# A change to a kernel

A Trainium2 kernel in raw Bass. Each change is traced through the code before it is run; then its result is given, and at the end why.

## The inputs

From the reference program:

~~~python
kernel_name = 'mk_adj_ffn_d1_adj_r2_77c9ef'
~~~

The reference program's inputs, by name, type and shape:

~~~text
x: float32 [10000, 128]
adj: float32 [10000, 10000]
L0_gnn_item_feat: float32 [10000, 128]
L0_gnn_W_item: float32 [128, 128]
L0_gnn_b_item: float32 [128]
L0_gnn_W_user: float32 [128, 128]
L0_gnn_b_user: float32 [128]
L0_ffn_W_gat: float32 [128, 16]
L0_ffn_att_src: float32 [4, 4]
L0_ffn_att_dst: float32 [4, 4]
L0_ffn_b_gat: float32 [16]
L0_ffn_ln_gamma: float32 [16]
L0_ffn_ln_beta: float32 [16]
L0_ffn_W1: float32 [4, 128, 256]
L0_ffn_b1: float32 [4, 256]
L0_ffn_W2: float32 [4, 256, 128]
L0_ffn_b2: float32 [4, 128]
L0_ffn_edge_index: int32 [2, 524288]
~~~

## The kernel

This version passes the check below. Parts that the changes do not touch are left out, as marked.

~~~python
from contextlib import ExitStack
import concourse.bass as bass
from concourse import mybir
ALU = mybir.AluOpType
ACT = mybir.ActivationFunctionType
F32 = mybir.dt.float32
BF16 = mybir.dt.bfloat16
I32 = mybir.dt.int32
AX_X = mybir.AxisListType.X
P = 128
SRC_BITS = 14
LO_BITS = 7
BIG = float(2.0 ** 100)
# ... lines 14 to 17 left out
def center(v, link, agg, bias, squares, col, blocks):
    _, _, width = agg.shape
    link(v.tensor_tensor(agg, agg, bias[:, :].unsqueeze(1).broadcast_to([P, blocks, width]), ALU.add))
# ... lines 21 to 57 left out
def adj_ffn_kernel(nc, x, adj, item_feat, W_item, b_item, W_user, b_user, W_gat, att_src, att_dst, b_gat,
                   ln_gamma, ln_beta, W1, b1, W2, b2, edge_index, out):
    N, D = x.shape
# ... lines 61 to 74 left out
    LOADS = [5] * 6 + [4] * 12
    assert sum(LOADS) == KT
    LOFF = [sum(LOADS[:c]) for c in range(len(LOADS))]
    NLD = len(LOADS)
    LW = max(LOADS) * 32
    CHUNKS = LOADS
    assert sum(CHUNKS) == KT
    COFF = [sum(CHUNKS[:c]) for c in range(len(CHUNKS))]
    NCH = len(CHUNKS)
    PER = NCH // NLD
# ... lines 85 to 87 left out
    assert NLD % NRAW == 0 and NCH % NT == 0
    EC = E // P
    HC = EC // 2
    VH = 736
    VC = 2 * VH
    UC = 480
    NBLK = NB * BATCH // P
# ... lines 95 to 99 left out
    NTRI = BATCH // P * TPB // TRI
    ROWS_AS = NTRI * PARTS * HEADS
    TINY = float(2.0 ** -126)
    OUT_OF_LIST = 131072
    EMPTY = 200 << SRC_BITS
    HIST_FROM = 11
    HIST_N = 22
# ... lines 107 to 117 stand in the diff
    lanes_dram = nc.dram_tensor("edge_lanes", [NBLK, CAP], BF16).ap()
    with ExitStack() as ctx:
        def sb(name, shape, dt=F32):
            return ctx.enter_context(nc.sbuf_tensor(name, shape, dt))
        def pb(name, shape, dt=F32):
            return ctx.enter_context(nc.psum_tensor(name, shape, dt))
        ident = sb("ident", [P, P])
        identb = sb("identb", [P, P], BF16)
        ones = sb("ones", [P, P])
        iota_lane = sb("iota_lane", [P, P], BF16)
        lane_col = sb("lane_col", [P, 1])
        iota_blk = sb("iota_blk", [P, NBLK])
# ... lines 130 to 132 left out
        left_count = sb("left_count", [P, 1], I32)
        source = sb("source", [P, NBLK * TPB], I32)
# ... lines 135 to 137 left out
        slot = hsb("slot", [P, UC], I32)
        pay = hsb("pay", [P, UC], I32)
# ... lines 140 to 147 left out
        def psem(name):
            return prep.enter_context(nc.semaphore(name))
        edge_x = psb("edge_x", [P, HC], I32)
        edge_y = psb("edge_y", [P, HC], I32)
        bufA = psb("bufA", [P, HC], I32)
        bufB = psb("bufB", [P, HC], I32)
        bufC = psb("bufC", [P, HC], I32)
        valid = psb("valid", [P, VC], I32)
        codeB = psb("codeB", [P, VC], I32)
# ... lines 157 to 168 left out
        both = psb("both", [P, PAIRS])
        hist_ps = prep.enter_context(nc.psum_tensor("hist_ps", [NBLK, P], F32))
        base_ps = prep.enter_context(nc.psum_tensor("base_ps", [P, NBLK], F32))
        s_ld = psem("edges_loaded")
        s_free = psem("edge_buffers_free")
        s_ldy = psem("second_destinations_loaded")
        s_ldx = psem("second_sources_loaded")
        s_const = psem("constants_ready")
        s_prep = psem("prep_step")
        s_hot = psem("onehots_ready")
        s_side = psem("lane_sides_ready")
        s_cum = psem("running_counts_read")
        s_step = psem("counts_parted")
# ... lines 182 to 192 stand in the diff
            def step(ins, width=0):
                n[0] += 1
                ins.then_inc(s_prep, 1)
                yield 0.1 + width / 960.0
                dve.wait_ge(s_prep, n[0])
            def compact(key, shift, length, spare, marks, kept):
                for bit in compact_stages(length):
# ... lines 200 to 204 left out
                    if not last:
                        yield from step(v.scalar_tensor_tensor(out=spare[:, nxt:length], in0=marks[:, nxt:length],
                                                               scalar=0.0, in1=shift[:, nxt:length],
                                                               op0=ALU.is_equal, op1=ALU.mult), length - nxt)
                        if length - bit > nxt:
                            yield from step(v.copy_predicated(spare[:, nxt:length - bit], marks[:, nxt + bit:length],
                                                              shift[:, nxt + bit:length]), length - nxt - bit)
                    yield from step(v.copy_predicated(key[:, 0:m], marks[:, bit:bit + m], key[:, bit:bit + m]), m)
                    spare, shift = shift, spare
            invalid, holes = bufA[:, :].bitcast(F32), bufB[:, :].bitcast(F32)
            for h, (code, src) in enumerate(((edge_x, edge_y), (edge_y, edge_x))):
# ... lines 216 to 219 left out
                yield from step(v.tensor_scalar(invalid, code[:, :], float(N), None, ALU.is_ge), HC / 2)
                yield from step(v.tensor_tensor_scan(holes, invalid, invalid, 0.0, ALU.add, ALU.max), HC)
                yield from step(v.scalar_tensor_tensor(out=bufC[:, :], in0=invalid, scalar=0.0, in1=holes,
                                                       op0=ALU.is_equal, op1=ALU.mult), HC)
                yield from step(v.tensor_scalar(nval[:, h:h + 1], holes[:, HC - 1:HC], -1.0, float(HC),
                                                ALU.mult, ALU.add))
                yield from step(v.tensor_scalar(code[:, :], code[:, :], SRC_BITS, None, ALU.logical_shift_left), HC / 2)
                if h == 1:
                    dve.wait_ge(s_ldx, 16)
                yield from step(v.tensor_scalar(src[:, :], src[:, :], float(N - 1), None, ALU.min), HC / 2)
                yield from step(v.tensor_tensor(code[:, :], code[:, :], src[:, :], ALU.bitwise_or), HC)
                if h == 0:
                    v.nop().then_inc(s_free, 1)
                yield from compact(code[:, :], bufC[:, :], HC, bufB[:, :], bufA[:, :], VH)
                yield from step(v.tensor_copy(valid[:, h * VH:(h + 1) * VH], code[:, 0:VH]), VH / 2)
                if h == 0:
                    v.nop().then_inc(s_free, 1)
            dve.wait_ge(s_const, 1)
            dst_i, work, live_i, clamped_i, loose_i = (t[:, 0:VC] for t in (bufA, bufB, bufC, edge_x, edge_y))
# ... lines 239 to 243 left out
            yield from step(v.scalar_tensor_tensor(out=clamped, in0=work, scalar=float(N - 1), in1=live,
                                                   op0=ALU.is_ge, op1=ALU.mult), VC)
            yield from step(v.scalar_tensor_tensor(out=loose, in0=work, scalar=float(N - 1), in1=live,
                                                   op0=ALU.is_lt, op1=ALU.mult), VC)
            yield from step(v.tensor_scalar(dst_i, valid[:, :], SRC_BITS, None, ALU.logical_shift_right), VC / 2)
            yield from step(v.tensor_scalar(dst_i, dst_i, float(N), None, ALU.min), VC / 2)
# ... lines 250 to 253 left out
            yield from step(v.scalar_tensor_tensor(out=blk_edge[:, :], in0=clamped, scalar=float(P), in1=work,
                                                   op0=ALU.mult, op1=ALU.add), VC)
            yield from step(v.memset(side_lane[:, 0, 0, :], 0.0))
            yield from step(v.memset(hot_blk[:, 0, 0, :], 0.0))
            v.nop().then_inc(s_z, 1)
            fixed, holes2, shift2, marks2 = dst_i.bitcast(F32), work.bitcast(F32), live_i, clamped_i
            yield from step(v.tensor_scalar(fixed, loose, 0.0, None, ALU.is_equal), VC / 2)
            yield from step(v.tensor_tensor_scan(holes2, fixed, fixed, 0.0, ALU.add, ALU.max), VC)
            yield from step(v.tensor_tensor(shift2, loose, holes2, ALU.mult), VC)
            yield from step(v.tensor_scalar(nval[:, 2:3], holes2[:, VC - 1:VC], -1.0, float(VC), ALU.mult, ALU.add))
            yield from compact(codeB[:, :], shift2, VC, dst_i, marks2, UC)
# ... lines 265 to 271 stand in the diff
            yield from step(v.tensor_scalar(c[6], short, SRC_BITS + LO_BITS, None, ALU.logical_shift_right), UC / 2)
            yield from step(v.tensor_scalar(c[6], c[6], float(NBLK - 1), None, ALU.min), UC / 2)
            yield from step(v.tensor_scalar(live2, iota_col[:, 0:UC], nval[:, 2:3], None, ALU.is_lt), UC / 2)
# ... lines 275 to 289 stand in the diff
            yield from step(v.tensor_scalar(second, second, float(SHARE), None, ALU.mult))
            v.nop().then_inc(s_tot, 1)
            yield "bases"
            dve.wait_ge(s_base, 1)
            yield from step(v.tensor_scalar(base[:, :], base_ps[:, :], float(MOST), None, ALU.min))
# ... lines 295 to 304 stand in the diff
            yield from step(v.scalar_tensor_tensor(out=rank, in0=rank, scalar=float(SHARE), in1=same,
                                                   op0=ALU.mult, op1=ALU.subtract), UC)
            yield from step(v.tensor_tensor(rank, rank, keep, ALU.mult), UC)
            yield from step(v.tensor_tensor(rank, rank, same, ALU.add), UC)
            yield from step(v.scalar_tensor_tensor(out=keep, in0=rank, scalar=float(CAP), in1=live2,
                                                   op0=ALU.is_le, op1=ALU.mult), UC)
            yield from step(v.tensor_tensor_scan(count, live2, keep, 0.0, ALU.add, ALU.subtract), UC)
            yield from step(v.scalar_tensor_tensor(out=same, in0=blk_of, scalar=float(CAP), in1=rank,
                                                   op0=ALU.mult, op1=ALU.add), UC)
            yield from step(v.tensor_scalar(same, same, float(-(P * CAP + 1 + OUT_OF_LIST)), None, ALU.add), UC / 2)
            yield from step(v.tensor_tensor(same, same, keep, ALU.mult), UC)
            yield from step(v.tensor_scalar(slot[:, :], same, float(OUT_OF_LIST), None, ALU.add), UC / 2)
            v.nop().then_inc(s_slot, 1)
            yield from step(v.tensor_scalar(nval[:, 0:2], nval[:, 0:2], float(-VH), 0.0, ALU.add, ALU.max))
            yield from step(v.tensor_scalar(nval[:, 2:3], nval[:, 2:3], float(-UC), 0.0, ALU.add, ALU.max))
# ... lines 320 to 332 stand in the diff
        with setup:
            def ssb(name, shape, dt=F32):
                return setup.enter_context(nc.sbuf_tensor(name, shape, dt))
            def sem(name):
                return setup.enter_context(nc.semaphore(name))
            items = ssb("items", [P, KT, D])
            items_rest = ssb("items_rest", [RES, D])
            items_t = ssb("items_t", [P, 2, 4, P])
# ... lines 341 to 347 left out
            empties = ssb("empties", [P, NBLK * TPB], I32)
# ... lines 349 to 363 left out
            def _(sp):
                sp.dma_start(edge_x[:, :], e_halves[1, 0]).then_inc(s_ld, 16)
                sp.dma_start(edge_y[:, :], e_halves[0, 0]).then_inc(s_ld, 16)
# ... lines 367 to 382 left out
            def _(pool):
# ... lines 384 to 386 left out
                nc.gpsimd.iota(iota_blk[:, :], [[1, NBLK]], base=P, channel_multiplier=0,
# ... lines 388 to 394 left out
                nc.gpsimd.memset(ones[:, :], 1.0).then_inc(s_pool, 1)
# ... lines 396 to 401 left out
                nc.gpsimd.affine_select(out=tri[:, :], in_=ones[:, :], compare_op=ALU.is_gt, fill=0.0, base=0,
                                        pattern=[[1, P]], channel_multiplier=-1).then_inc(s_pool, 1)
                pool.wait_ge(s_pool, 12)
                pool.nop().then_inc(s_const, 1)
# ... lines 406 to 414 left out
                pool.dma_start(edge_y[:, :], e_halves[1, 1]).then_inc(s_ldy, 16)
# ... lines 416 to 480 left out
            def _(dve):
                n = [0]
                v = nc.vector
                def link(ins):
                    n[0] += 1
                    ins.then_inc(s_dve, 1)
# ... lines 487 to 492 left out
                run_prep(prep_chain, 40.0)
# ... lines 494 to 497 left out
        with one:
            def osb(name, shape, dt=F32):
                return one.enter_context(nc.sbuf_tensor(name, shape, dt))
            def sem(name):
                return one.enter_context(nc.semaphore(name))
# ... lines 503 to 514 left out
            y = osb("y", [P, 4, D])
            yT = osb("yT", [P, BATCH])
            rows = osb("rows", [P, 2, 4, ROW])
            ignored = osb("ignored", [P, 2, 4, D], BF16)
            eps_col = osb("eps_col", [P, 1])
            total = osb("total", [P, 2, 4])
            minus = osb("minus", [P, 2, 4])
            spread = osb("spread", [P, 2, 4])
# ... lines 523 to 530 stand in the diff
            y_ps = one.enter_context(nc.psum_tensor("y_ps", [P, 4, P], F32))
            row_ps = one.enter_context(nc.psum_tensor("row_ps", [P, 4, ROW], F32))
            s_raw = [sem(f"adj_loaded{k}") for k in range(NRAW)]
            s_turn = sem("adj_turned")
            s_mm = sem("chunk_multiplied")
            s_rawr = sem("rest_loaded")
            s_turnr = sem("rest_turned")
            s_mmr = sem("rest_multiplied")
# ... lines 539 to 548 left out
            s_relu = sem("relu_done")
            s_rt = sem("r_turned")
            s_x1 = sem("x1_ready")
            s_y = sem("y_ready")
            s_yt = sem("y_turned")
            s_ytc = sem("yT_copied")
            s_row = sem("rows_projected")
            s_rowc = sem("rows_copied")
# ... lines 557 to 562 stand in the diff
            s_lists = sem("lists_loaded")
            s_rows2 = sem("lane_rows_ready")
            s_lanes = sem("lane_rows_stored")
            s_past = sem("waits_passed")
            def wait(eng, s, value):
                if not isinstance(value, int) or value > 0:
                    eng.wait_ge(s, value)
            def wait_alone(eng, s, value):
                wait(eng, s, value)
                if not isinstance(value, int):
                    eng.nop().then_inc(s_past, 1)
            def batches(eng, body, tail=None):
                for i in range(3):
                    body(i, i % 2)
                with eng.Fori(0, (NB - 4) // 2) as k:
# ... lines 578 to 580 left out
                if tail is not None:
# ... lines 582 to 604 left out
            def _(pool):
# ... lines 606 to 608 left out
                for j in range(UC):
# ... lines 610 to 612 left out
                pool.wait_ge(s_scat, 16 * UC)
# ... lines 614 to 620 left out
            def _(sp):
                def body(i, par):
                    last = isinstance(i, int) and i == NB - 1
                    n_rows = LAST_ROWS if last else BATCH
                    u0 = i * BATCH
                    def rows_of(t, n, i):
                        at = i * BATCH
                        return t[at:at + n, :] if isinstance(at, int) else t[bass.ds(at, n), :]
                    if isinstance(i, int) and i == 0:
                        sp.wait_ge(s_zero, 1)
                    wait_alone(sp, s_x1, i - 1)
                    whole_x, over_x = divmod(n_rows, P)
                    sp.dma_start(xt[:, par, 0:whole_x, :],
                                 rows_of(x, whole_x * P, i).rearrange("(t p) f -> p t f", p=P)).then_inc(s_x[par], 16)
                    if over_x:
                        sp.dma_start(xt[0:over_x, par, whole_x, :], x[u0 + whole_x * P:u0 + n_rows, :]
                                     ).then_inc(s_x[par], 16)
                    wait_alone(sp, s_turnr, i)
                    load_rows(sp, i, raw_rest[:, :, 0:RES], slice(KT * P, NI), s_rawr)
                    for c in range(NLD):
                        load_span(sp, i, c, (0, 1))
                batches(sp, body)
            @block.tensor
            def _(pe):
# ... lines 645 to 672 left out
                def body(i, par, hist=None):
                    first = isinstance(i, int) and i == 0
                    cols = LAST_COLS if isinstance(i, int) and i == NB - 1 else BATCH
                    wait(pe, s_relu, i - 1)
                    pe.wait_ge(s_turnr, i + 1)
                    nc.tensor.matmul(acc[par][:, 0:cols], h_rest[:, :], turned_rest[0:RES, 0:cols // 32, :], start=True, stop=False,
                                     skip_group_check=True).then_inc(s_mmr, 1)
                    for c, nb in enumerate(CHUNKS):
                        pe.wait_ge(s_turn, i * NCH + c + 1)
                        t = turned[:, c % NT, 0:GR * 32 * nb].rearrange("p (g b r) -> p g b r", g=GR, b=nb)
                        for b in range(nb):
                            mm = nc.tensor.matmul(acc[par][:, 0:cols], h_items[:, COFF[c] + b, :], t[:, 0:cols // 32, b, :],
                                                  start=False, stop=False, skip_group_check=True)
                        mm.then_inc(s_mm, 1)
                        if hist is not None:
                            histogram(*hist, c)
                        if c == 2 and not first:
                            turn_r(i)
                        if c == 5:
                            pe.wait_ge(s_u, i + 1)
                            wait(pe, s_utc, i)
                            for k in range(4):
                                mm = nc.tensor.transpose(u_ps[:, k, :], u[:, k, :], ident[:, :])
                            mm.then_inc(s_ut, 1)
                        if c == 12 and not first:
                            turn_y(i)
                        if c == 14 and not first:
                            project(i)
                    pe.wait_ge(s_utc, i + 1)
                    nc.tensor.matmul(acc[par][:, 0:cols], w_userT[:, :], uT[:, 0:cols], start=False, stop=True,
                                     skip_group_check=True).then_inc(s_wu, 1)
# ... lines 704 to 709 left out
                with pe.Fori(0, (BASE_AFTER - 2) // 2) as k:
# ... lines 711 to 714 left out
                with pe.Fori(0, (HIST_FROM - 1 - BASE_AFTER) // 2) as k:
                    body(k * 2 + BASE_AFTER + 1, 1)
                    body(k * 2 + BASE_AFTER + 2, 0)
# ... lines 718 to 720 left out
                for i in range(HIST_FROM, NB):
                    body(i, i % 2, ((i - HIST_FROM) * HIST_N, HIST_N if i < NB - 1 else HIST_LAST))
                pe.wait_ge(s_left, 1)
                nc.tensor.matmul(base_ps[:, 0:1], ones[:, :], nval[:, 4:5], start=True, stop=True).then_inc(s_leftp, 1)
# ... lines 725 to 728 left out
            def _(act):
                def relu(i, par):
                    act.wait_ge(s_wu, i)
                    wait(act, s_rt, i - 1)
                    nc.scalar.activation(rT[:, :], acc[par][:, :], ACT.Relu, bias=bias_user[:, 0:1]).then_inc(s_relu, 1)
                def deviate(src, which, value):
                    for k in range(4):
                        ins = nc.scalar.activation(ignored[:, 0, k, :], src[:, k, :], ACT.Identity,
                                                   accum_out=total[:, which, k:k + 1])
                    ins.then_inc(s_sum, 1)
                    wait_alone(act, s_sum, value)
                    nc.scalar.activation(minus[:, which, :], total[:, which, :], ACT.Copy, scale=-1.0 / D
                                         ).then_inc(s_mean, 1)
                    wait_alone(act, s_mean, value)
                    for k in range(4):
                        ins = nc.scalar.activation(ignored[:, 1, k, :], src[:, k, :], ACT.Square,
                                                   bias=minus[:, which, k:k + 1],
                                                   accum_out=spread[:, which, k:k + 1])
                    ins.then_inc(s_sq, 1)
                    wait_alone(act, s_sq, value)
                    nc.scalar.activation(dev[:, which, :], spread[:, which, :], ACT.Sqrt, bias=eps_col[:, :],
                                         scale=1.0 / D).then_inc(s_dev, 1)
                def normalize(dst, src, which, value):
                    act.wait_ge(s_inv, value)
                    for k in range(4):
                        ins = nc.scalar.activation(dst[:, k, :], src[:, k, :], ACT.Identity,
                                                   bias=shift[:, which, k:k + 1], scale=rdev[:, which, k:k + 1])
                    return ins
# ... lines 757 to 774 left out
                def sides(i, c):
                    if c < 0:
                        i, c = i - 1, c + NCH
                    if not isinstance(i, int) or i < HIST_FROM:
                        return
                    g0, n = (i - HIST_FROM) * HIST_N, HIST_N if i < NB - 1 else HIST_LAST
                    for g in range(g0 + c * n // NCH, g0 + (c + 1) * n // NCH):
                        act.wait_ge(s_hist, max(g - NSIDE, -1) + 3)
                        for j in range(HG):
# ... lines 784 to 791 stand in the diff
                    if first:
                        act.wait_ge(s_zero, 1)
                    for c in range(0, 3):
                        load(i, c)
                    act.wait_ge(s_x[par], half(i, par) * 16 + 16 + (16 if isinstance(i, int) and i == NB - 1 else 0))
                    deviate(xt[:, par, :, :], 0, 1 if first else i * 2)
                    for c in range(3, 5):
                        load(i, c)
                    if not first:
                        relu(i, 1 - par)
                    load(i, 5)
                    normalize(u, xt[:, par, :, :], 0, 1 if first else i * 2).then_inc(s_u, 1)
                    for c in range(6, 9):
                        load(i, c)
                    act.wait_ge(s_ut, i + 1)
                    wait(act, s_wu, i)
                    nc.scalar.activation(uT[:, :], u_ps[:, :, :], ACT.Copy).then_inc(s_utc, 1)
                    load(i, 9)
                    if not first:
                        act.wait_ge(s_x1, i)
                        deviate(x1[:, 1 - par, :, :], 1, i * 2 + 1)
                    for c in range(10, 13):
                        load(i, c)
                    if not first:
                        normalize(y, x1[:, 1 - par, :, :], 1, i * 2 + 1).then_inc(s_y, 1)
                        act.dma_start(dram_rows(x1_dram, i), x1[:, 1 - par, :, :]).then_inc(s_x1st[1 - par], 16)
                    for c in range(13, 16):
                        load(i, c)
                    if not first:
                        turn_out(i)
                    for c in range(16, 18):
                        load(i, c)
                    if not first:
                        rows_out(i, 1 - par)
                def tail(i, par):
                    for c in range(SIDE_LAG):
                        sides(i, c - SIDE_LAG)
                    relu(i, 1)
                    act.wait_ge(s_x1, i)
                    deviate(x1[:, 1, :, :], 1, i * 2)
                    normalize(y, x1[:, 1, :, :], 1, i * 2).then_inc(s_y, 1)
                    act.dma_start(dram_rows(x1_dram, i), x1[:, 1, :, :]).then_inc(s_x1st[1], 16)
                    turn_out(i)
                    rows_out(i, 1)
                    for k in range(2):
# ... lines 837 to 847 stand in the diff
                tail(NB, 0)
            @block.vector
            def _(dve):
                v = nc.vector
                at = [0, 0]
                def link(ins):
                    at[1] += 1
                    ins.then_inc(s_dve, 1)
# ... lines 856 to 864 left out
                    dve.wait_ge(s_x[par], half(i - 1, par) * 16 + 16 + (16 if isinstance(i, int) and i == NB else 0))
                    v.tensor_tensor(x1[:, par, :, :], r_ps[:, :, :], xt[:, par, :, :], ALU.add).then_inc(s_x1, 1)
                def onehots(g0, n, c):
                    for idx in range(c * n // NCH, (c + 1) * n // NCH):
                        dve.wait_ge(s_hist, g0 + idx + 1 if not isinstance(g0 + idx, int) or g0 + idx else 2)
                        for j in range(HG):
                            at_e = (g0 + idx) * HG + j
                            edge = blk_edge[:, at_e:at_e + 1] if isinstance(at_e, int) else blk_edge[:, bass.ds(at_e, 1)]
# ... lines 873 to 881 stand in the diff
                    last = isinstance(i, int) and i == NB - 1
                    if first:
                        v.memset(xt[:, :, :, :], 0.0)
                        v.memset(eps_col[:, :], LN_EPS)
                        v.memset(raw_rest[:, :, :], 0.0).then_inc(s_zero, 1)
                    wait(dve, s_mmr, i)
                    dve.wait_ge(s_rawr, (i + 1) * 16 + (16 if last else 0))
                    v.transpose(turned_rest[:, :, :].rearrange("p g r -> p (g r)"),
                                raw_rest[:, :, :].rearrange("p g r -> p (g r)")).then_inc(s_turnr, 1)
                    for c, nb in enumerate(CHUNKS):
                        n = (LAST_COLS if last else BATCH) * nb
                        wait(dve, s_mm, i * NCH + c - NT + 1)
                        ld, piece = divmod(c, PER)
                        if piece == 0:
                            extra = 64 * (ld // NRAW + 1) if last else 0
                            dve.wait_ge(s_raw[ld % NRAW], (i * (NLD // NRAW) + ld // NRAW + 1) * 64 + extra)
                        groups = n // (32 * nb)
                        span = raw[:, ld % NRAW, 0:GR * 32 * LOADS[ld]].rearrange("p (g w) -> p g w", g=GR)
                        v.transpose(turned[:, c % NT, 0:n].rearrange("p (g w) -> p g w", g=groups),
                                    span[:, 0:groups, piece * nb * 32:(piece + 1) * nb * 32]).then_inc(s_turn, 1)
# ... lines 902 to 908 stand in the diff
                            add_x(i, 1 - par)
                        if c == 10 and not first:
                            invert(1, i * 2 + 1)
                def tail(i, par):
                    at[0], at[1] = (NB - 1) * 2 + 1, 0
                    add_x(i, 1)
                    invert(1, i * 2)
# ... lines 916 to 922 left out
                    dve.wait_ge(s_leftp, 1)
                    v.tensor_copy(left_count[:, :], base_ps[:, 0:1])
                    dve.wait_ge(s_cum, 1)
                    v.tensor_tensor(stepped[:, 1:P], sided[:, 1:P], sided[:, 0:P - 1], ALU.subtract
                                    ).then_inc(s_step, 1)
                    v.tensor_tensor(stepped[:, 0:1], sided[:, 0:1], sided[:, P - 1:P], ALU.add).then_inc(s_step, 1)
                    dve.wait_ge(s_clamp, 1)
# ... lines 930 to 937 stand in the diff
                    body(k * 2 + HIST_FROM + 1, 0, (k * (2 * HIST_N) + HIST_N, HIST_N))
                body(NB - 1, 1, ((NB - 1 - HIST_FROM) * HIST_N, HIST_LAST))
                tail(NB, 0)
        prep.close()
        pass_one.close()
        UB = BATCH // P
        UT = UB * TPB
# ... lines 945 to 951 left out
        NX = 4
# ... lines 953 to 960 left out
        assert NB % PAIR == 0
        two = ExitStack()
        with two:
            def tsb(name, shape, dt=F32):
                return two.enter_context(nc.sbuf_tensor(name, shape, dt))
            def sem(name):
                return two.enter_context(nc.semaphore(name))
# ... lines 968 to 1283 left out
            def _(act):
# ... lines 1285 to 1313 left out
                def mask(i, k):
# ... lines 1315 to 1318 left out
                    nc.scalar.activation(maskT[:, i % 2, k * TP8:(k + 1) * TP8, :], hotT[:, i % 2, k * TP8:(k + 1) * TP8, :],
                                         ACT.Copy, bias=-BIG, scale=BIG).then_inc(s_mask, 1)
                def gelu(i, f):
# ... lines 1322 to 1325 left out
                    nc.scalar.activation(hidden[:, i % NHB, f, 0:cols_of(i)], hid_ps[:, 0:cols_of(i)], ACT.Gelu,
                                         bias=b1_sb[:, e, k:k + 1]).then_inc(s_gelu, 1)
                def body(i):
# ... lines 1329 to 1344 left out
                    if group is not None:
# ... lines 1346 to 1365 left out
                    if coming is not None:
# ... lines 1367 to 1378 left out
            def _(dve):
                v = nc.vector
                steps = [0]
                def link(ins):
                    steps[0] += 1
                    ins.then_inc(s_dve, 1)
# ... lines 1385 to 1398 left out
                def hots(i):
                    dve.wait_ge(s_bc[i % 2], (i // 2 + 1) * 16)
                    v.tensor_scalar(hotT[:, i % 2, :, :].rearrange("q t p -> q (t p)"), lane_bc[:, i % 2, :],
                                    lane_col[:, 0:1], None, ALU.is_equal).then_inc(s_hotT, 1)
# ... lines 1403 to 1432 left out
                def sums(i):
# ... lines 1434 to 1438 left out
                    v.nop().then_inc(s_nd, 1)
                    dve.wait_ge(s_dve, steps[0])
                def maxima(i, tri):
                    dve.wait_ge(s_mask, i * NTP + (tri * TRI + TRI - 1) // TP8 + 1)
                    for h in range(HEADS):
                        n = i * MX + tri * HEADS + h
                        dve.wait_ge(s_as, n + 1)
                        v.tensor_tensor_reduce(
                            out=junk[:, h, :], in0=as_ps[n % NAS][:, 0:TRI * P],
                            in1=maskT[:, i % 2, tri * TRI:(tri + 1) * TRI, :].rearrange("q t p -> q (t p)"),
                            scale=1.0, scalar=-BIG, op0=ALU.add, op1=ALU.max,
                            accum_out=mx[:, tri // 2, tri % 2, h:h + 1]).then_inc(s_mx, 1)
# ... lines 1451 to 1500 left out
                def combine(i, b):
# ... lines 1502 to 1504 left out
                    for e in range(EXP):
                        ins = v.scalar_tensor_tensor(out=x1u[:, i % NX, b, :], in0=bank_of(i * UB + b)[:, e, :],
                                                     scalar=gate[:, i % PAIR * UB + b, e:e + 1], in1=x1u[:, i % NX, b, :],
                                                     op0=ALU.mult, op1=ALU.add)
                        if e < EXP - 1:
                            link(ins)
                        else:
                            ins.then_inc(s_comb, 1)
# ... lines 1513 to 1515 left out
                link(v.tensor_scalar(no_clamp[:, :], clamp_count[:, :], 0.0, -BIG, ALU.is_equal, ALU.mult))
# ... lines 1517 to 1522 left out
                def constants():
# ... lines 1524 to 1532 left out
                    link(v.nop())
# ... lines 1534 to 1539 left out
                def body(i):
# ... lines 1541 to 1553 left out
                    if group is not None:
# ... lines 1555 to 1564 left out
                    if group is not None:
# ... lines 1566 to 1576 left out
                    if behind:
                        sums(i - 1)
# ... lines 1579 to 1582 left out
                    if coming is not None:
# ... lines 1584 to 1594 left out
        with every:
# ... lines 1596 to 1599 left out
            def sem(name):
                return every.enter_context(nc.semaphore(name))
            all_src = gsb("all_src", [P, EC], I32)
            all_dst = gsb("all_dst", [P, EC], I32)
            col_src = gsb("col_src", [P, 1], I32)
# ... lines 1605 to 1663 left out
            def wait_alone(eng, s, value):
                eng.wait_ge(s, value)
                eng.nop().then_inc(s_past, 1)
            def each_block(eng, body):
                with eng.Fori(0, FULL) as b:
# ... lines 1669 to 1688 left out
                    def body(b, n):
                        sp.wait_ge(s_gfree, b + 1)
                        yb = yT_dram[b // 4] if isinstance(b, int) else yT_dram[bass.ds(b // 4, 1)].rearrange(
                            "a p c -> p (a c)")
                        at = (b % 4) * P
                        yb = yb[:, at:at + P] if isinstance(b, int) else yb[:, bass.ds(at, P)]
                        sp.dma_start(gy[:, :], yb).then_inc(s_gyx, 16)
                        sp.dma_start(gx1[0:n, :], lanes_of(x1_dram, b, n)).then_inc(s_gyx, 16)
                    each_block(sp, body)
            @block.gpsimd
            def _(pool):
                left = pool.value_load(left_count[0:1, 0:1], min_val=0, max_val=E)
                with pool.If(left > 0):
                    nc.gpsimd.iota(node_id[:, :], [[P, NBLK]], base=0, channel_multiplier=1,
                                   allow_small_or_imprecise_dtypes=True).then_inc(s_gid, 1)
                    with pool.Fori(0, ALL_COLS) as k:
# ... lines 1705 to 1709 left out
            def _(pe):
                left = pe.value_load(left_count[0:1, 0:1], min_val=0, max_val=E)
                with pe.If(left > 0):
                    with pe.Fori(0, ALL_COLS) as k:
                        pe.wait_ge(s_gdiag, k + 1)
                        nc.tensor.matmul(wide_ps[:, :, :], ones[:, :], diag[:, 0:HEADS, :], start=True, stop=True)
                        nc.tensor.matmul(dst_ps[:, :], ones[:, :], diag[:, HEADS, :], start=True, stop=True
                                         ).then_inc(s_gwide, 1)
                        with pe.Fori(0, NBLK) as b:
# ... lines 1719 to 1730 left out
                    def body(b, n):
                        pe.wait_ge(s_gyx, (b + 1) * 32)
                        for f in range(EXP * HALF_FF):
                            e, k = divmod(f, HALF_FF)
                            mm = nc.tensor.matmul(ghid_ps[f // 4][:, f % 4, :], gw1[:, e, k * P:(k + 1) * P], gy[:, :],
                                                  start=(f % 4 == 0), stop=True, skip_group_check=True)
                        mm.then_inc(s_ghm, 1)
                        pe.wait_ge(s_gha, b + 1)
                        nc.tensor.matmul(gout_ps[:, :, :], ones[0:1, :], gb2[:, :], start=True, stop=False,
                                         skip_group_check=True)
                        for e in range(EXP):
                            for k in range(HALF_FF):
                                mm = nc.tensor.matmul(gout_ps[:, e, :], ghid[:, e * HALF_FF + k, :], gw2[:, e, k, :],
                                                      start=False, stop=(k == HALF_FF - 1), skip_group_check=True)
                        mm.then_inc(s_gex, 1)
                    each_block(pe, body)
            @block.scalar
            def _(act):
                left = act.value_load(left_count[0:1, 0:1], min_val=0, max_val=E)
                with act.If(left > 0):
                    with act.Fori(0, ALL_COLS) as k:
                        with act.Fori(0, NBLK) as b:
# ... lines 1753 to 1758 left out
                    def body(b, n):
                        act.wait_ge(s_ghm, b + 1)
                        for f in range(EXP * HALF_FF):
                            e, k = divmod(f, HALF_FF)
                            ins = nc.scalar.activation(ghid[:, f, :], ghid_ps[f // 4][:, f % 4, :], ACT.Gelu,
                                                       bias=gb1[:, e, k:k + 1])
                        ins.then_inc(s_gha, 1)
                        act.wait_ge(s_gsq, b + 1)
                        nc.scalar.activation(gcol[:, 3, :], gcol[:, 2, :], ACT.Sqrt).then_inc(s_gsd, 1)
                        act.wait_ge(s_gge, b + 1)
                        nc.scalar.activation(gexps[:, :, :], gcmp[:, :, :], ACT.Exp).then_inc(s_ggd, 1)
                        act.wait_ge(s_gcols, b + 1)
                        act.dma_start(lanes_of(out, b, n), gx1[0:n, :]).then_inc(s_gout, 16)
# ... lines 1772 to 1774 left out
            def _(dve):
                v = nc.vector
                at = [0, 0]
                def link(ins):
                    at[1] += 1
                    ins.then_inc(s_dve, 1)
                    dve.wait_ge(s_dve, at[0] + at[1])
                left = dve.value_load(left_count[0:1, 0:1], min_val=0, max_val=E)
                with dve.If(left > 0):
                    dve.wait_ge(s_gin, 16 * G_LOADS)
                    dve.wait_ge(s_gid, 1)
                    link(v.tensor_scalar(all_src[:, :], all_src[:, :], float(N - 1), None, ALU.min))
# ... lines 1787 to 1794 left out
                    with dve.Fori(0, ALL_COLS) as k:
# ... lines 1796 to 1802 left out
                        v.nop().then_inc(s_gdiag, 1)
# ... lines 1804 to 1806 left out
                        v.nop().then_inc(s_past, 1)
                        assert at[1] == COL_LINKS
                        with dve.Fori(0, NBLK) as b:
# ... lines 1810 to 1837 left out
                    assert GOT == BLK_LINKS, GOT
                    AFTER = ALL_COLS * (COL_LINKS + NBLK * BLK_LINKS) + SETUP
                    v.memset(gx1[:, :], 0.0).then_inc(s_gfree, 1)
                    def body(b, n):
                        at[0], at[1] = b * G_TAIL_LINKS + AFTER, 0
                        sums = run_sum[:, b:b + 1, :] if isinstance(b, int) else run_sum[:, bass.ds(b, 1), :]
                        link(v.tensor_scalar(gexps[:, :, :], sums[:, :, HE:ND], 1e-16, None, ALU.add))
                        link(v.reciprocal(gexps[:, :, :], gexps[:, :, :]))
                        h4 = "p b (h k) -> p b h k"
                        link(v.tensor_tensor(gagg[:, :, :].rearrange(h4, h=HEADS), sums[:, :, 0:HE].rearrange(h4, h=HEADS),
                                             gexps[:, :, :].unsqueeze(3).broadcast_to([P, 1, HEADS, EXP]), ALU.mult))
                        center(v, link, gagg[:, :, :], gbg, gsq, gcol, 1).then_inc(s_gsq, 1)
                        dve.wait_ge(s_gsd, b + 1)
                        rank_scores(v, link, gagg[:, :, :], ggamma, gbeta, gcol, gscore, gorder, gcmp, 1
                                    ).then_inc(s_gge, 1)
                        dve.wait_ge(s_ggd, b + 1)
                        link(share_gates(v, link, gorder, gexps, gcol, ggate[:, :, :], 1))
                        dve.wait_ge(s_gyx, (b + 1) * 32)
                        dve.wait_ge(s_gex, b + 1)
                        for e in range(EXP):
                            ins = v.scalar_tensor_tensor(out=gx1[:, :], in0=gout_ps[:, e, :], scalar=ggate[:, 0, e:e + 1],
                                                         in1=gx1[:, :], op0=ALU.mult, op1=ALU.add)
                            if e < EXP - 1:
                                link(ins)
                            else:
                                ins.then_inc(s_gcols, 1)
                        dve.wait_ge(s_gout, (b + 1) * 16)
                        v.nop().then_inc(s_gfree, 1)
                    each_block(dve, body)
                    assert at[1] == G_TAIL_LINKS, at[1]
# ... lines 1868 to 1885 left out
~~~

## The check

Each version is built for the chip and then run in the instruction-level simulator with its race detector on. The run must end, and the outputs must be finite and agree with the reference within bounds. A version can fail by a data race, a semaphore race, a deadlock, NaN or inf, wrong values, a read of memory that it has not written, or a refusal by the build. The simulator fills memory that was never written with NaN and refuses most reads of bytes that still belong to an earlier tile.

## Change 1, to the kernel above

~~~diff
--- before.py
+++ after.py
@@ -107,11 +107,15 @@
     NSIDE = 3
     SIDE_LAG = 2
     HIST_LAST = VC // HG - (NB - 1 - HIST_FROM) * HIST_N
-    BASE_AFTER = 6
+    BASE_AFTER = 8
+    COUNT_FROM = (7, 9)
+    READY_BY = (7, 7)
+    NSAME = 4
     PAIRS = NBLK // 2
     SHARE = 4096
     MOST = 2000
     ROUND = float(3 * 2 ** 22)
+    SECOND = 0.5 - 0.5 / SHARE
     assert NBLK % 2 == 0 and MOST + UC < SHARE and MOST > CAP
     assert VC % (2 * HG) == 0 and HIST_N % 2 == 0 and HIST_LAST > 0
     lists = nc.dram_tensor("edge_lists", [NBLK * CAP, 1], I32).ap()
@@ -182,11 +186,19 @@
         s_clamp = psem("counts_turned")
         s_hist = psem("onehots_used")
         s_z = psem("histogram_cleared")
+        s_pair = psem("pairs_ready")
+        s_both = psem("pairs_counted")
+        s_same = psem("pair_members_ready")
+        s_ranked = psem("pair_ranked")
         s_tot = psem("totals_ready")
         s_base = psem("bases_ready")
         s_left = psem("leftover_ready")
         s_leftp = psem("leftover_summed")
         s_slot = psem("slots_ready")
+        members = [bufC[:, k * UC:(k + 1) * UC].bitcast(F32) for k in range(NSAME)]
+        apart = [edge_y[:, k * UC:(k + 1) * UC].bitcast(F32) for k in range(2)]
+        pair_of = edge_y[:, 2 * UC:3 * UC].bitcast(F32)
+        assert NSAME * UC <= HC
         e_halves = edge_index.rearrange("a (p h c) -> a h p c", p=P, h=2)
         def prep_steps(dve, v):
             n = [0]
@@ -265,7 +277,6 @@
             c = [b[:, k * UC:(k + 1) * UC] for b in (bufA, bufB) for k in range(HC // UC)]
             blk_of, live2, same, count = (c[k].bitcast(F32) for k in range(4))
             rank, keep = c[4].bitcast(F32), c[5].bitcast(F32)
-            pair_of, share = c[6].bitcast(F32), c[7].bitcast(F32)
             short = codeB[:, 0:UC]
             yield from step(v.tensor_scalar(pay[:, :], short, (1 << (SRC_BITS + LO_BITS)) - 1, None,
                                             ALU.bitwise_and), UC / 2)
@@ -275,15 +286,13 @@
             yield from step(v.scalar_tensor_tensor(out=blk_of, in0=live2, scalar=float(P), in1=c[6],
                                                    op0=ALU.mult, op1=ALU.add), UC)
             yield from step(v.tensor_scalar(keep, blk_of, float(P + PAIRS), None, ALU.is_ge), UC / 2)
-            yield from step(v.scalar_tensor_tensor(out=pair_of, in0=keep, scalar=float(-PAIRS), in1=blk_of,
+            yield from step(v.scalar_tensor_tensor(out=pair_of, in0=keep, scalar=SECOND - PAIRS, in1=blk_of,
                                                    op0=ALU.mult, op1=ALU.add), UC)
-            yield from step(v.tensor_scalar(share, keep, 1.0 / SHARE - 1.0, 1.0, ALU.mult, ALU.add), UC / 2)
             yield from step(v.memset(rank, 0.0), UC / 2)
+            v.nop().then_inc(s_pair, 1)
+            yield "pairs"
+            dve.wait_ge(s_both, PAIRS)
             first, second = tot[:, 0:PAIRS], tot[:, PAIRS:NBLK]
-            for b in range(PAIRS):
-                yield from step(v.scalar_tensor_tensor(out=same, in0=pair_of, scalar=iota_blk[:, b:b + 1], in1=share,
-                                                       op0=ALU.is_equal, op1=ALU.mult,
-                                                       accum_out=both[:, b:b + 1]), UC)
             yield from step(v.tensor_scalar(first, both[:, :], ROUND, None, ALU.add))
             yield from step(v.tensor_scalar(first, first, -ROUND, None, ALU.add))
             yield from step(v.tensor_tensor(second, both[:, :], first, ALU.subtract))
@@ -295,10 +304,12 @@
             yield from step(v.scalar_tensor_tensor(out=both[:, :], in0=base[:, PAIRS:NBLK], scalar=1.0 / SHARE,
                                                    in1=base[:, 0:PAIRS], op0=ALU.mult, op1=ALU.add))
             for b in range(PAIRS):
-                yield from step(v.scalar_tensor_tensor(out=same, in0=pair_of, scalar=iota_blk[:, b:b + 1], in1=share,
-                                                       op0=ALU.is_equal, op1=ALU.mult), UC)
-                yield from step(v.tensor_tensor_scan(count, same, same, both[:, b:b + 1], ALU.add, ALU.max), UC)
-                yield from step(v.copy_predicated(rank, same.bitcast(I32), count), UC)
+                dve.wait_ge(s_same, b + 1)
+                member = members[b % NSAME]
+                yield from step(v.tensor_tensor_scan(count, member, member, both[:, b:b + 1], ALU.add, ALU.max), UC)
+                v.copy_predicated(rank, member.bitcast(I32), count).then_inc(s_ranked, 1)
+                yield 0.1 + UC / 960.0
+                dve.wait_ge(s_ranked, b + 1)
             yield from step(v.tensor_scalar(same, rank, -0.305, ROUND, ALU.add, ALU.add), UC / 2)
             yield from step(v.tensor_scalar(same, same, -ROUND, None, ALU.add), UC / 2)
             yield from step(v.tensor_tensor(rank, rank, same, ALU.subtract), UC)
@@ -320,13 +331,15 @@
             yield from step(v.tensor_reduce(nval[:, 3:4], nval[:, 0:3], AX_X, ALU.add))
             yield from step(v.tensor_tensor(nval[:, 4:5], nval[:, 3:4], count[:, UC - 1:UC], ALU.add))
             v.nop().then_inc(s_left, 1)
+        credit = [0.0]
         def run_prep(steps, budget):
-            spent = 0.0
-            while spent < budget:
+            credit[0] += budget
+            while credit[0] > 0.0:
                 cost = next(steps, None)
-                if cost is None or cost == "bases":
+                if cost is None or cost in ("pairs", "bases"):
+                    credit[0] = 0.0
                     return False
-                spent += cost
+                credit[0] -= cost
             return True
         prep_chain = prep_steps(nc.vector, nc.vector)
         setup = ExitStack()
@@ -523,8 +536,8 @@
             dev = osb("dev", [P, 2, 4])
             rdev = osb("rdev", [P, 2, 4])
             shift = osb("shift", [P, 2, 4])
-            PREP_US = 1.1
-            RANK_US = 0.9
+            PREP_US = 1.52
+            RANK_US = 1.35
             acc = [one.enter_context(nc.psum_tensor(f"acc{k}", [P, BATCH], F32)) for k in range(2)]
             u_ps = one.enter_context(nc.psum_tensor("u_ps", [P, 4, P], F32))
             r_ps = one.enter_context(nc.psum_tensor("r_ps", [P, 4, P], F32))
@@ -557,6 +570,7 @@
             s_x1st = [sem(f"x1_stored{k}") for k in range(2)]
             s_ytst = sem("yT_stored")
             s_rowst = [sem(f"rows_stored{k}") for k in range(2)]
+            s_apart = sem("pair_distances_ready")
             s_dve = sem("vector_step")
             s_scat = sem("edges_scattered")
             s_zero = sem("rest_cleared")
@@ -784,8 +798,32 @@
                             ins = nc.scalar.activation(side_lane[:, g % NSIDE, j, :], iota_lane[:, :], ACT.Sign,
                                                        bias=lane_edge[:, g * HG + j:g * HG + j + 1])
                         ins.then_inc(s_side, 1)
+                def member(b, out, **sums):
+                    ins = nc.scalar.activation(apart[b % 2], pair_of, ACT.Abs, bias=iota_blk[:, b:b + 1], scale=-1.0)
+                    ins.then_inc(s_apart, 1)
+                    aparts[0] += 1
+                    act.wait_ge(s_apart, aparts[0])
+                    return nc.scalar.activation(out, apart[b % 2], ACT.Relu, bias=ones[:, 0:1], scale=-2.0, **sums)
+                aparts = [0]
+                counting = [(COUNT_FROM[0], c) for c in range(COUNT_FROM[1], NLD)] + [(BASE_AFTER, c) for c in range(NLD)]
+                ranking = [(i, c) for i in range(BASE_AFTER + 1, HIST_FROM) for c in range(NLD)][:-3]
+                def share_of(places, place):
+                    k = places.index(place)
+                    return range(k * PAIRS // len(places), (k + 1) * PAIRS // len(places))
+                def pairs(i, c):
+                    if (i, c) == COUNT_FROM:
+                        act.wait_ge(s_pair, 1)
+                    if (i, c) in counting:
+                        for b in share_of(counting, (i, c)):
+                            member(b, members[b % NSAME], accum_out=both[:, b:b + 1]).then_inc(s_both, 1)
+                    if (i, c) in ranking:
+                        for b in share_of(ranking, (i, c)):
+                            if b >= NSAME:
+                                act.wait_ge(s_ranked, b - NSAME + 1)
+                            member(b, members[b % NSAME]).then_inc(s_same, 1)
                 def load(i, c):
                     load_span(act, i, c, (2, 3))
+                    pairs(i, c)
                     sides(i, c - SIDE_LAG)
                 def body(i, par):
                     first = isinstance(i, int) and i == 0
@@ -837,11 +875,8 @@
                         act.wait_ge(s_x1st[k], NB // 2 * 16)
                         act.wait_ge(s_rowst[k], NB // 2 * 16)
                     act.wait_ge(s_ytst, NB * 16)
-                for i in range(3):
+                for i in range(HIST_FROM):
                     body(i, i % 2)
-                with act.Fori(0, (HIST_FROM - 3) // 2) as k:
-                    body(k * 2 + 3, 1)
-                    body(k * 2 + 4, 0)
                 act.wait_ge(s_z, 1)
                 for i in range(HIST_FROM, NB):
                     body(i, i % 2)
@@ -873,9 +908,12 @@
                             ins = v.tensor_scalar(hot_blk[:, idx % 2, j, :], iota_tail[:, :], edge, None, ALU.is_equal)
                         ins.then_inc(s_hot, 1)
                 going = [True]
-                def prepare(i):
-                    if going[0] or i > BASE_AFTER:
-                        going[0] = run_prep(prep_chain, RANK_US if i > BASE_AFTER else PREP_US)
+                def prepare(i, c):
+                    if (i, c) <= READY_BY:
+                        if going[0]:
+                            going[0] = run_prep(prep_chain, 1e9 if (i, c) == READY_BY else PREP_US)
+                    elif i > BASE_AFTER and going[0]:
+                        going[0] = run_prep(prep_chain, RANK_US)
                 def body(i, par, hist=None):
                     first = isinstance(i, int) and i == 0
                     at[0], at[1] = (0, 0) if first else ((i - 1) * 2 + 1, 0)
@@ -902,7 +940,7 @@
                         if hist is not None:
                             onehots(*hist, c)
                         else:
-                            prepare(i)
+                            prepare(i, c)
                         if c == 3:
                             invert(0, 1 if first else i * 2)
                         if c == 6 and not first:
@@ -930,8 +968,9 @@
                     v.tensor_scalar(clamp_count[:, :], base_ps[:, :], 0.5, None, ALU.mult)
                 for i in range(HIST_FROM):
                     body(i, i % 2)
-                    if i == BASE_AFTER and going[0]:
-                        going[0] = run_prep(prep_chain, 1e9)
+                    if i == BASE_AFTER:
+                        run_prep(prep_chain, 1e9)
+                        going[0] = True
                 run_prep(prep_chain, 1e9)
                 with dve.Fori(0, (NB - 1 - HIST_FROM) // 2) as k:
                     body(k * 2 + HIST_FROM, 1, (k * (2 * HIST_N), HIST_N))
~~~

### Trace

1. Hunks in order.
- Constants: BASE_AFTER 6→8; new COUNT_FROM (7,9), READY_BY (7,7), NSAME 4, SECOND.
- New semaphores s_pair, s_both, s_same, s_ranked. Views: `members` (four UC slices of bufC), `apart` and `pair_of` (three UC slices of edge_y).
- `share` is dropped; `pair_of` moves from bufA/bufB to edge_y and gains SECOND. The DVE counting loop becomes a "pairs" yield and a wait on s_both.
- Ranking loop: DVE takes masks from ACT through s_same and answers through s_ranked.
- run_prep carries credit; budgets become 1.52 and 1.35.
- s_apart is added; ACT gets `member` and `pairs`, called in `load`; its Fori over batches 3 to 10 is unrolled.
- DVE `prepare(i, c)` and the forced run after batch 8 change.

2. Do the masks have the old values? `pair_of` is 128+b for a first-half block, and 128+b+0.5-2^-13 for its partner (SHARE=4096). That needs 21 significant bits, so fp32 holds it. iota_blk has base=P, so `Abs` with scale=-1 gives d=0, d=0.5-2^-13, or 0.5+2^-13 for the pair above the partner. `Relu` of 1-2d gives 1, then 2^-12 = 1/SHARE, then -2^-12 clamped to 0. Other pairs have d≥1 and give 0. A dead edge keeps a bare block number without P; it lies at least 1 below 128 as long as NBLK is under 128. The masks equal the old `same`, and zero stays a zero bit pattern for copy_predicated.

3. Operands. ACT reads SBUF fp32 views with [P,1] biases `iota_blk[:, b:b+1]` and `ones[:, 0:1]`, both fp32. The Trainium skill on ScalarE gives out = func(scale*in+bias) with pointer operands and an accumulator output. The accumulated sum is count + count/4096 with counts ≤480, which is exact. `deviate` reuses `total` in the same way, without clearing.

4. Who writes those bytes first? DVE writes pair_of through `step`, whose wait on s_prep precedes the nop on s_pair. ACT waits s_pair at (7,9), before its first member. iota_blk and ones come from Pool, which signals s_const; DVE waited s_const before s_pair, so the chain covers ACT.

5. Are bufC and edge_y free by then? bufC holds shift2, and `loose` is edge_y; both end with the codeB compact or earlier, and each step is waited. The second edge_y DMA was consumed at h=1. The list c uses only bufA and bufB. The lines declaring lane_edge are left out; nothing printed puts it in these bytes. The span 3*UC=1440 lies under NSAME*UC=1920, asserted ≤HC.

6. Same-engine reuse on ACT. Abs(b) writes apart[b%2]; Relu(b) reads it after `act.wait_ge(s_apart, aparts[0])`. Abs(b+2) overwrites it. Is Relu(b) finished? ACT passed the wait for Abs(b+1), issued after Relu(b). The skill's PSUM page calls the ScalarE queue strict FIFO, so completion of Abs(b+1) covers Relu(b). Writes to members[b%4] during counting are four apart and covered likewise, with no reader.

7. s_both rises once per pair. DVE waits for PAIRS before reading `both`. DVE later rewrites `both` when all ACT accumulations are done. Ranking members 0 to 3 carry no s_ranked wait, but DVE never reads them during counting. From b=4 ACT waits b-3, reached only after the copy of pair b-4. DVE's scan waits s_same b+1; the copy follows the s_prep wait, and the next scan follows s_ranked. No hazard on `count` or `rank`.

8. Can ACT hang at (7,9)? DVE must reach "pairs" at (7,7), where the budget is 1e9. DVE chunk 7 needs load 7, relu before load 5, dev before load 3, and PE up to some chunk ≤7. ACT issues all these before load 9; its own s_ut wait needs only PE chunk 5. So s_pair arrives.

9. Batch 8. Counting has 9+18=27 places and ends at (8,17). DVE waits s_both after all of body(8) is issued, so ACT's remaining loads have their buffers. run_prep then emits s_tot and stops at "bases"; the visible credit reset and `going[0] = True` leave batch 9 startable. PE's visible loops: the first Fori runs 3 trips, and the second runs 1 trip over 9 and 10. The lines with the base matmul are left out, but both loops follow BASE_AFTER and parity holds (8 is even). DVE meets s_base at (9,0), after PE's input s_tot exists.

10. Ranking has 36-3=33 places. The shape lines are left out; VC, HIST_N and KT suggest NB=20 and PAIRS=40. Each pair costs 1.2, after 0.2 for two small steps. At call m DVE has emitted j half steps, the least j with 0.2+0.6j ≥ 1.35m.
- Call 1 (9,0): j=2, needs s_same 1; ACT place 1 gives 1.
- Call 2 (9,1): j=5, needs 3; ACT gives 3 at place 3, one load ahead. Is that load free? It needs only chunk 2-NRAW turned; chunks 0 and 1 already are, enough for NRAW≥2.
- Call 4 (9,3), before invert(0): needs 5; ACT gives 6 at load 4, before the normalize that waits on this invert. No cycle.
- Call 7 (9,6): needs 8, has 8. Call 10 (9,9): needs 12, has 12. Call 11 (9,10), before invert(1): needs 13, has 13, and load 10 precedes that normalize.
- Call 18 (9,17): needs 21, has 21. Call 19: needs 22, has 23.

11. The other direction: ACT place 33 (10,14), b=39, needs s_ranked 36. DVE call 32 (10,13) has j=72, so 36 pairs are ranked, and load 13 is already issued. Place 32 needs 34; call 31 gives 35. Early places have more slack. The final run_prep drains the rest, since all s_same increments are issued by (10,14).

12. Unrolled ACT. `wait_alone` with ints drops only the s_past nop. `sides` returns for i<HIST_FROM. `(i, c)` comparisons now see plain ints; DVE calls prepare only without hist, i<11. Five semaphores are added; the total is not formable from the printed lines.

13. Weighing: masks match exactly, and every cross-engine handoff closes. The riskiest access is ACT's overwrite of members[b%4] while DVE ranks, closed by `act.wait_ge(s_ranked, b - NSAME + 1)`; the two-way schedule there closes by the counts in steps 10 and 11. Remaining doubt lies in left-out shapes (NRAW, PAIRS). The forecast is a pass.

Verdict before the run: it passes the check (chance of passing: 84 in 100).

### Result

The version passed the check. It also gave the right result on a Trainium2 chip.

## Why change 1 passed

A near version deadlocked:

~~~text
DeadlockException: Deadlock detected!
simulate(): machine quiescent with 45 timeline(s) still parked — deadlock:
  core 0 I-12074: parked on SemWait { wait: SyncWait { sync_type: semaphore, id: 115, ant_name: Some("pair_members_ready"), wait_mode: sem_ge_imm, wait_value: Some(27), wait_reg: None }, receive_overhead_ns: 7 }
  core 0 I-2563: parked on SemWait { wait: SyncWait { sync_type: semaphore, id: 136, ant_name: Some("adj_turned"), wait_mode: sem_ge_reg, wait_value: None, wait_reg: Some("SP_tmp_2560") }, receive_overhead_ns: 0 }
[cut]
~~~

From that version to this one:

~~~diff
--- before.py
+++ after.py
@@ -538,5 +538,5 @@
             shift = osb("shift", [P, 2, 4])
             PREP_US = 1.52
-            RANK_US = 1.5
+            RANK_US = 1.35
             acc = [one.enter_context(nc.psum_tensor(f"acc{k}", [P, BATCH], F32)) for k in range(2)]
             u_ps = one.enter_context(nc.psum_tensor("u_ps", [P, 4, P], F32))
@@ -807,5 +807,5 @@
                 aparts = [0]
                 counting = [(COUNT_FROM[0], c) for c in range(COUNT_FROM[1], NLD)] + [(BASE_AFTER, c) for c in range(NLD)]
-                ranking = [(i, c) for i in range(BASE_AFTER + 1, HIST_FROM) for c in range(NLD)]
+                ranking = [(i, c) for i in range(BASE_AFTER + 1, HIST_FROM) for c in range(NLD)][:-3]
                 def share_of(places, place):
                     k = places.index(place)
~~~

The tight place is the two-way schedule between DVE and ACT in batches 9 and 10. DVE emits `dve.wait_ge(s_same, b + 1)` inside `prepare(i, c)`, ahead of `invert(0, ...)` at `c == 3`. ACT issues members only in `load`, and after load 5 its `normalize` waits for that `invert`. So by (10,3) DVE must not ask for more than ACT has issued through (10,5), which is place 24.

The near version's wait for 27 fits this exactly if PAIRS is 40, a shape that is not printed. With 36 places, ACT has issued 24*40//36 = 26 members. With RANK_US 1.5, call 21 at (10,2) reaches half step 53, the scan of pair 26, which waits for 27. The message names `pair_members_ready` at 27. The SP wait on `adj_turned` is likely a consequence, since DVE no longer turns chunks.

In this version `[:-3]` gives 24*40//33 = 29 members, and `RANK_US = 1.35` makes call 22 at (10,3) need only 25. By the same count either edit alone would clear this point (29 against 28, or 26 against 25); not run. The rule comes from the code: in-order engines with waits in both directions. In the opposite direction, `act.wait_ge(s_ranked, b - NSAME + 1)` also holds: 36 is needed at (10,14), and 36 are ranked by (10,13).

The trace in hindsight. The forecast was right. Step 10 decided it: its model of 0.2 plus 0.6 per half step against 40 members over 33 places is the right one, and the near message supports its guess of PAIRS=40. Its sampling stopped at call 19, so it never tested the place where the near version hung, before `invert` at (10,3). There call 22 needs 25 and ACT has 29. Step 13 therefore leaned on a check that was not written out.

Steps 10 and 11 rested on guessed shapes, and step 9 on the left-out base matmul lines. The pass settles the doubts over NRAW and the semaphore total for this build, and the chip run gave the right result.

To carry over. When work paced by a budget on one engine waits for items that another engine issues at fixed places, compare cumulative need with cumulative supply at every point where the supplier itself waits for the consumer, in each batch and not only the first.
